# A change to a kernel

A Trainium2 kernel in Tile. Each change is traced through the code before it is run; then its result is given, and at the end why.

## The inputs

The reference program's inputs, by name, type and shape:

~~~text
L0_attn_hidden_states: float32 [8, 512, 256]
L0_attn_attention_mask: float32 [4, 256]
L0_attn_rel_embeddings: float32 [128, 256]
L0_attn_Wq: float32 [256, 256]
L0_attn_bq: float32 [256]
L0_attn_Wk: float32 [256, 256]
L0_attn_bk: float32 [256]
L0_attn_Wv: float32 [256, 256]
L0_attn_bv: float32 [256]
L0_attn_Wo: float32 [256, 256]
L0_attn_bo: float32 [256]
L0_attn_ln_scale: float32 [256]
L0_attn_ln_bias: float32 [256]
L0_ffn_W1: float32 [1024, 256]
L0_ffn_b1: float32 [1024]
L0_ffn_W2: float32 [256, 1024]
L0_ffn_b2: float32 [256]
L0_ffn_scale: float32 []
L1_attn_Wqkv: float32 [768, 256]
L1_attn_bqkv: float32 [768]
L1_attn_Wproj: float32 [256, 256]
L1_attn_bproj: float32 [256]
L1_ffn_router_weight: float32 [32, 256]
L1_ffn_router_bias: float32 [32]
L1_ffn_gate_w: float32 [32, 128, 256]
L1_ffn_up_w: float32 [32, 128, 256]
L1_ffn_down_w: float32 [32, 256, 128]
L1_ffn_shared_gate_w: float32 [256, 256]
L1_ffn_shared_up_w: float32 [256, 256]
L1_ffn_shared_down_w: float32 [256, 256]
~~~

## The kernel

This version passes the check below. Parts that the changes do not touch are left out, as marked.

~~~python
from collections import deque
from contextlib import ExitStack
from functools import partial
import numpy as np
import concourse.bass as bass
import concourse.tile as tile
from concourse import mybir
from concourse._compat import with_exitstack
from concourse.masks import make_identity
F32 = mybir.dt.float32
I32 = mybir.dt.int32
U32 = mybir.dt.uint32
# ... lines 13 to 15 left out
PSUM = bass.MemoryType.PSUM
DRAM = bass.MemoryType.DRAM
P = 128
B, S, H = 8, 512, 256
NT = S // P
NK = H // P
NH, HD = 16, 16
NG = 4
NC = NG // 2
W = 256
WIN = 3 * P
NSHIFT = 4
AHEAD = 5
SCALE = 1.0 / float(np.sqrt(np.float32(48.0)))
FF = 1024
NF = FF // P
NE = 32
# ... lines 33 to 40 left out
def _batch_norm_stats(nc, pool, tiles, eps, mhalf):
    n = len(tiles)
    mv = pool.tile([P, n, 2], F32, tag=f"mv{n}", name="mv")
    for i, t in enumerate(tiles):
        st = pool.tile([P, 6], F32, tag="bnst", name="st", bufs=4)
        nc.vector.bn_stats(st, t)
        nc.vector.bn_aggr(mv[:, i, :], st)
    var = pool.tile([P, n], F32, tag=f"var{n}", name="var")
    nc.vector.tensor_scalar(var, mv[:, :, 1], eps, None, ALU.add)
# ... lines 50 to 58 left out
        on = self.pattern[self.n % len(self.pattern)]
# ... lines 60 to 64 left out
def _transpose_rows(nc, psum, evac, outT, tiles, ident):
    n = len(tiles)
    for k in range(NK):
        pt = psum.tile([P, S], F32, tag="misc", name="pt")
        for i, t in enumerate(tiles):
            nc.tensor.transpose(pt[:, i * P : (i + 1) * P], t[:, k * P : (k + 1) * P], ident)
        evac(outT[:, k, :], pt[:, : n * P])
def _l0_attention(nc, tc, a, x, ident, mhalf, carry, prefetch):
    with ExitStack() as ctx:
# ... lines 74 to 86 left out
        posw = carry.tile([P, 2, NG, W], F32, tag="w2", name="pos")
        posc, posp = posw[:, 0], posw[:, 1]
# ... lines 89 to 97 left out
        def busy(n, w):
            idle = misc("idle")
            for _ in range(n):
                nc.tensor.matmul(idle, w[:, :P], w[:, :S], start=True, stop=True)
        def turn(b, k):
            pt = misc("pt")
            for t in range(NT):
                nc.tensor.transpose(pt[:, t * P : (t + 1) * P], xns[b % 3][:, t, k * P : (k + 1) * P], ident)
            evac(xnT[:, k, :], pt)
        now = -1
        shift = [dram.tile([4 * P, 2 * W], F32, tag=f"shift{n}", name=f"shift{n}") for n in range(NSHIFT)]
# ... lines 109 to 111 left out
        for p in range(2):
            for i, width in ((0, S + 2 * P), (1, S + 3 * P)):
                w = wp.tile([P, 2, width], F32, tag=f"winc{i}{p}", name="winc")
                cleared.append(w)
                winc[2 * i + p], winc[2 * (NT - 1 - i) + p] = w[:, :, :S], w[:, :, width - S :]
        def values(b, t):
# ... lines 118 to 123 left out
            for o in range(2):
                s = slice(o * H // 2, (o + 1) * H // 2)
                nc.vector.tensor_tensor(
                    vs[b % 2][:, t, o, :, HD * o : HD * o + HD], by_head(pv[:, s]), by_head(rows["bv"][:, s]), ALU.add
# ... lines 128 to 136 left out
                            w[:, k, 4 * g : 4 * g + 4, :].rearrange("p h e -> p (h e)"),
                            xnT[:, k, :],
                            start=k == 0,
                            stop=k == NK - 1,
                        )
                    return
                if n == 0:
                    sm[b, g] = [sb.tile([P, S], F32, tag=f"sm{m}", name=f"sm{m}") for m in range(4)]
                for m in (n, n + 1):
                    nc.scalar.activation(sm[b, g][m], pqs[n], AF.Identity, bias=bias[:, m, g : g + 1], scale=scale)
            return [partial(half, wq, 0, -SCALE), partial(half, wk, 2, 1.0)]
        first = projection(0, 0)
        with tc.tile_pool(name="a_pos", bufs=1) as pp:
            b_rows = {n: pp.tile([P, NH, 32], F32, tag=n, name=n) for n in ("bq", "bk")}
            relT = pp.tile([P, NK, P], F32, tag="relT", name="relT")
            oh = pp.tile([P, 2, W], F32, tag="oh", name="oh")
            tail = pp.tile([P, 2], F32, tag="tail", name="tail")
            nc.sync.dma_start(wk.rearrange("p k h e -> p k (h e)"), a["wk_pad"].rearrange("(k p) m -> p k m", p=P))
            nc.sync.dma_start(relT, a["relT"].rearrange("(k p) m -> p k m", p=P))
            nc.scalar.dma_start(b_rows["bk"].rearrange("p h e -> p (h e)"), a["bk_pad"].partition_broadcast(P))
            nc.sync.dma_start(wq.rearrange("p k h e -> p k (h e)"), a["wq_pad"].rearrange("(k p) m -> p k m", p=P))
            nc.scalar.dma_start(b_rows["bq"].rearrange("p h e -> p (h e)"), a["bq_pad"].partition_broadcast(P))
            nc.sync.dma_start(oh, a["onehot"].rearrange("t p w -> p t w"))
            nc.scalar.dma_start(tail, a["tail"])
            nc.sync.dma_start(wv, a["wv"].rearrange("(k p) m -> p k m", p=P))
            for name in ("bv", "bo", "ln_scale", "ln_bias"):
# ... lines 163 to 170 stand in the diff
                nc.sync.dma_start(d.rearrange("(p q) w -> p (q w)", p=P), zeros)
            nc.sync.dma_start(wo, a["wo_rows"].rearrange("(g p) m -> p g m", p=P))
            for name in ("bo", "ln_scale", "ln_bias"):
                nc.sync.dma_start(rows[name], a[name].partition_broadcast(P))
            for b in range(1, 5):
                load(b)
            def normalized(pool, b):
                stats = []
                def measure(t):
                    stats.append(_batch_norm_stats(nc, pool, [x[b][:, i, :] for i in (t, t + 1)], 1e-5, mhalf))
                def norm(t):
                    for i in range(2):
                        _normalize(nc, xns[b % 3][:, t + i, :], x[b][:, t + i, :], *stats[t // 2], i)
                return [partial(f, t) for f in (measure, norm) for t in (0, 2)]
            ready = normalized(pp, 0)
            measure, norm = ready[:2], ready[2:]
            def position_keys(lhsT, out):
                ps = misc("pk_ps")
                keys = ps[:, :H].rearrange("p (h d) -> p h d", d=HD)
                for k in range(NK):
                    nc.tensor.matmul(keys, lhsT(k), wk[:, k, :, :HD], start=k == 0, stop=k == NK - 1)
                nc.vector.tensor_tensor(
                    out, keys, b_rows["bk"][:, :, :HD], ALU.add
                )
            pk = pp.tile([P, NH, 32], F32, tag="pk", name="pk")
            ends = []
            def products():
                for (w, name), e0 in (((wq, "bq"), HD), ((wk, "bk"), HD + 2)):
                    for n, f in enumerate(ends):
                        e = e0 + n
                        for part in (w[:, 0], w[:, 1], b_rows[name]):
                            prod = pp.tile([P, NH, HD], F32, tag="prod", name="prod", bufs=4)
                            nc.gpsimd.tensor_tensor(prod, part[:, :, :HD], f, ALU.mult)
                            nc.vector.tensor_reduce(
                                part[:, :, e : e + 1].rearrange("p h e -> p (h e)"), prod, AX.X, ALU.add
# ... lines 206 to 208 left out
            def bias_columns(n, name, e):
# ... lines 210 to 212 left out
                for g in range(NG):
                    c = NG * n + g
                    nc.tensor.matmul(
                        pb[:, c : c + 1],
                        row[:, 4 * g : 4 * g + 4, :].rearrange("p h e -> p (h e)"),
                        ident[:, 0:1],
# ... lines 219 to 221 left out
            with tc.manual_schedule():
# ... lines 223 to 225 left out
                busy(3, zeros)
                measure[0]()
                for n, c in enumerate((P - 1, 0)):
                    f = pp.tile([P, NH, HD], F32, tag=f"end{n}", name=f"end{n}")
                    position_keys(lambda k: relT[:, k, c : c + 1].to_broadcast([P, P]), f)
                    ends.append(f)
# ... lines 232 to 239 left out
                for g in range(NG):
                    for t, dst in ((0, posc), (1, posp)):
                        pe = ps_a.tile([P, S], F32, tag="psa", name="pe")
                        nc.tensor.matmul(
                            pe[:, :W], pk[:, 4 * g : 4 * g + 4, :].rearrange("p h e -> p (h e)"), oh[:, t, :], start=True, stop=True
                        )
                        nc.scalar.mul(dst[:, g, :], pe[:, :W], (1.0, -SCALE)[t])
                for t, dst in ((0, posc), (1, posp)):
                    nc.vector.tensor_copy(
                        dst[:, :, W - 1], tail[:, t : t + 1].to_broadcast([P, NG])
                    )
                for _ in range(3):
                    next(some)
                turn(0, 0)
                turn(0, 1)
                values(0, 0)
                values(0, 1)
                bias_columns(0, "bq", HD + 2)
                bias_columns(1, "bq", HD + 3)
                for _ in some:
                    pass
                values(0, 2)
                values(0, 3)
                first[0](0)
                bias_columns(2, "bk", HD)
                bias_columns(3, "bk", HD + 1)
                first[1](0)
                flat = bias.rearrange("p n g -> p (n g)")
                nc.vector.tensor_scalar(flat[:, : 2 * NG], pb[:, : 2 * NG], -SCALE, None, ALU.mult)
                nc.vector.tensor_copy(flat[:, 2 * NG :], pb[:, 2 * NG : 4 * NG])
                for w in cleared[3:]:
                    nc.vector.memset(w, 0.0)
        sb = pool("a_sb", 2)
        ctx_ps = ps_c.tile([P, S], F32, tag="ctx", name="ctx_ps")
        def near(i):
            lo, hi = max(0, i - 1), min(NT, i + 2)
# ... lines 276 to 282 stand in the diff
            def whole(f):
                f(0)
                f(1)
            return [partial(whole, f) for f in projection(b, g)]
        def heads(p):
            return [slice(32 * r, 32 * r + 32) for r in (2 * p, 2 * p + 1)]
        def strips(u, between=None):
            b, g, i, p = steps[u]
            s = sm[b, g]
            pas = [ps_a.tile([P, S], F32, tag="psa", name="pa") for j in range(2)]
            for t, (src, pos) in enumerate(((s[0], posc), (s[2], posp))):
                for pa, rs in zip(pas, heads(p)):
                    nc.tensor.matmul(
                        pa[:, t * W : (t + 1) * W], src[rs, i * P : (i + 1) * P], pos[rs, g, :], start=True, stop=True
                    )
                if t == 0 and between is not None:
                    between()
# ... lines 300 to 312 stand in the diff
            )
            wc = winc[u % (2 * NT)]
            wk_ = sb.tile([P, 2, WIN], F32, tag="winp", name="winp", bufs=8)
            def read():
                lo, hi, c0, c1 = near(i)
                for t, dst in ((1, wk_[:, :, c0:c1]), (0, wc[:, :, lo * P : hi * P])):
                    nc.sync.dma_start(
                        dst,
                        bass.AP(
                            d.tensor,
                            d.offset + t * 2 * W * P + P + c0,
# ... lines 324 to 338 stand in the diff
            s = sm[b, g]
            scs = [ps_s.tile([P, S], F32, tag="pss", name="sc") for j in range(2)]
            cut = i * P
            def part(side_, c0, c1):
                for sc, rs in zip(scs, heads(p)):
                    nc.tensor.matmul(
                        sc[:, c0:c1], s[side_][rs, cut : cut + P], s[2 + side_][rs, c0:c1], start=c0 == 0, stop=False,
                        skip_group_check=True,
# ... lines 347 to 365 stand in the diff
            low = sb.tile([P, 1], F32, tag="low", name="low", bufs=6)
            nc.vector.tensor_tensor_reduce(e, sc, wins[n][0][:, j, :], 1.0, -LOW, ALU.add, ALU.min, low)
            r = 2 * p + j
            r = 2 * r + g % 2
            nc.scalar.activation(e, e, AF.Exp, bias=low, scale=-1.0, accum_out=totals[b, g // 2][:, i, r : r + 1])
            return e
        def turned(es):
            banks = [ps_t.tile([P, S], F32, tag="pst", name="et_ps") for _ in range(2)]
            for j, e in enumerate(es):
                for m in range(NT):
                    for f, bank in enumerate(banks):
                        rs, c = slice(64 * f, 64 * f + 64), (j * NT + m) * 64
                        nc.tensor.transpose(bank[:, c : c + 64], e[rs, m * P : (m + 1) * P], ident[rs, rs])
            et = sb.tile([P, 2, 2, NT, 64], F32, tag="et", name="et", bufs=4)
            for f, bank in enumerate(banks):
                nc.vector.tensor_copy(et[:, f].rearrange("p j m q -> p (j m q)"), bank)
            return [et[:, :, j] for j in range(2)]
        def weigh(n, ets, part):
            b, g, i, _ = steps[n]
            odd = g % 2 == 1
            for m in range(2 * part, 2 * part + 2):
                for r, et in enumerate(ets):
                    nc.tensor.matmul(
                        ctx_ps[32 * r : 32 * r + 32, i * P : (i + 1) * P],
                        vs[b % 2][:, m, g % 2, g // 2 * 4 + r, :],
                        et[:, :, m, :],
                        start=m == 0 and i == 0 and not odd,
                        stop=m == NT - 1 and odd,
                        skip_group_check=True,
# ... lines 395 to 400 left out
            nc.vector.reciprocal(rec, totals.pop((b, g // 2)))
            wide = sb.tile([P, NT, P], F32, tag="wide", name="wide", bufs=1)
            nc.gpsimd.tensor_copy(
                wide.rearrange("p i (r e) -> p i r e", e=HD), rec.unsqueeze(3).to_broadcast([P, NT, 8, HD])
            )
            quotients[b].append(partial(divide, b, c, wide))
        def divide(b, c, wide):
            spread = ps_m.tile([P, S], F32, tag="misc", name="spread")
            for i in range(NT):
                nc.tensor.transpose(spread[:, i * P : (i + 1) * P], wide[:, i, :], ident)
            nc.vector.tensor_tensor(c, c, spread, ALU.mult)
            cns[b].append(c)
        def finish(b):
            xn = xns[b % 3]
            stats = []
            def out(t, bank, pool):
                po = bank("po")
# ... lines 418 to 421 left out
                nc.vector.tensor_tensor(xn[:, t, :], xn[:, t, :], po[:, :H], ALU.add)
                nc.gpsimd.tensor_tensor(xn[:, t, :], xn[:, t, :], rows["bo"], ALU.add)
            def measure(t, bank, pool):
                stats.append(_batch_norm_stats(nc, pool, [xn[:, i, :] for i in (t, t + 1)], 1e-7, mhalf))
            def norm(first, bank, pool):
                for t in (first, first + 1):
                    _normalize(nc, xn[:, t, :], xn[:, t, :], *stats[first // 2], t - first)
                    nc.gpsimd.tensor_tensor(xn[:, t, :], xn[:, t, :], rows["ln_scale"], ALU.mult)
                    nc.gpsimd.tensor_tensor(xn[:, t, :], xn[:, t, :], rows["ln_bias"], ALU.add)
                    nc.gpsimd.tensor_tensor(x[b][:, t, :], x[b][:, t, :], xn[:, t, :], ALU.add)
            return [*[partial(out, t) for t in range(NT)], *[partial(f, t) for f in (measure, norm) for t in (0, 2)]]
        plan, quotients = {}, {b: deque() for b in range(B)}
        def slot(steps, fs):
            for n, f in zip(steps, fs):
                plan.setdefault(n, []).append(f)
        for b in range(B):
# ... lines 438 to 441 left out
            done = finish(b)
            if b + 1 == B:
                rest.extend(done)
                continue
            slot((n + 36, n + 37, n + 38, n + 39, n + 40, n + 41, n + 48, n + 49), [partial(f, misc, sb) for f in done])
            slot((n + 24, n + 25), project(b + 1, 0))
            slot(range(n + 26, n + 30), [partial(values, b + 1, t) for t in range(NT)])
            slot((n + 20, n + 22), [partial(turn, b + 1, k) for k in range(NK)])
            slot((n - 8, n - 7, n, n + 1) if b else (0, 1, 8, 9), normalized(sb, b + 1))
        with tc.manual_schedule():
            for f in first:
                f(1)
            for u in range(AHEAD):
                strips(u)
                if u >= 2:
                    load(3 + u)
                if u < AHEAD - 1:
                    busy(1, posc[:, 0:2].rearrange("p g w -> p (g w)"))
            es, ets = None, deque()
            for now in range(len(steps) + 3):
                n = now
                if n < len(steps):
                    b, g, i, p = steps[n]
                    if (i, p) == (0, 0):
                        if g % 2 == 0:
                            totals[b, g // 2] = sb.tile([P, NT, 8], F32, tag="totals", name="totals", bufs=2)
                    scs, parts = products(n)
                    parts.pop(0)()
                    more = parts.pop() if parts else None
                    if n + AHEAD < len(steps):
                        strips(n + AHEAD, more)
# ... lines 473 to 494 stand in the diff
                    f(misc, sb)
            for n in sorted(plan):
                for f in plan[n]:
                    f()
    return rest
class _FFN:
    def __init__(self, nc, tc, a, x, ident, mhalf, carry, dram, rows):
        self.nc, self.tc, self.a, self.x, self.ident, self.mhalf = nc, tc, a, x, ident, mhalf
        self.carry, self.rows = carry, rows
        self.evac = _Evacuate(nc)
        self.b1 = carry.tile([P, NF], F32, tag="b1", name="b1")
        self.b2 = carry.tile([P, H], F32, tag="b2", name="b2")
        self.scale = carry.tile([P, 1], F32, tag="scale", name="scale")
        self.token_rows = [dram.tile([16, H], F32, tag=f"token_rows{n}", name=f"token_rows{n}") for n in range(2)]
        self.xn, self.xnT, self.stats, self.w = {}, {}, {}, {}
    def constants(self, *_):
        nc, a = self.nc, self.a
        nc.sync.dma_start(self.b1, a["b1_col"])
        nc.sync.dma_start(self.b2, a["b2"].partition_broadcast(P))
        nc.sync.dma_start(self.scale, a["lora_scale"].partition_broadcast(P))
    def load(self, *_):
        nc, a = self.nc, self.a
        self.w1 = self.carry.tile([P, NK, FF], F32, tag="w1", name="w1")
        nc.sync.dma_start(self.w1, a["w1T"].rearrange("(k p) m -> p k m", p=P))
    def load2(self, *_):
# ... lines 520 to 533 left out
    def measure(self, b, bank, pool):
# ... lines 535 to 537 left out
    def norm(self, b, bank, pool):
# ... lines 539 to 549 left out
    def spread_first(self, *_):
        self.first = self.even_rows(0, 0, self.carry, "xn2")
    def spread(self, b, pool):
        even = [self.even_rows(b, 0, pool, "even0") if b else self.first, self.even_rows(b, 1, pool, "even1")]
# ... lines 554 to 556 left out
    def turn(self, b, k, bank, pool):
# ... lines 558 to 561 left out
        pt = bank("pt")
        for t in range(NT):
            nc.tensor.transpose(pt[:, t * P : (t + 1) * P], self.xn[b][:, t, k * P : (k + 1) * P], self.ident)
# ... lines 565 to 568 left out
    def fold(self, b, n):
        nc = self.nc
        even, w1, w2 = self.w[b]
        for i in range(4):
            if n < 2:
                cols = slice(i * H, (i + 1) * H)
                nc.vector.scalar_tensor_tensor(
                    w1[:, n, cols], even[0][:, i, :], self.odd[:, n, i : i + 1], self.w1[:, n, cols], ALU.mult, ALU.add
                )
            else:
                view = lambda w: w.rearrange("p (r q) o -> p q r o", q=2)[:, n - 2, :, i * 64 : (i + 1) * 64]
                nc.vector.scalar_tensor_tensor(
# ... lines 581 to 585 left out
                    ALU.add,
                )
    def run(self, rest, after):
        nc, tc, x, rows = self.nc, self.tc, self.x, self.rows
        with ExitStack() as ctx:
# ... lines 591 to 597 left out
            def bank(name):
# ... lines 599 to 608 left out
            def output(b, t):
# ... lines 610 to 614 left out
                nc.vector.tensor_tensor(x[b][:, t, :], x[b][:, t, :], po[:, :H], ALU.add)
            def fill(n):
                part = slice(n * NS // B, (n + 1) * NS // B)
                to = rows.rearrange("(s p) c -> p s c", p=P)[:, part]
                filled.append(nc.sync.dma_start(to, empty.unsqueeze(1).to_broadcast([P, NS // B, ROW])))
            def number():
                with nc.allow_non_contiguous_dma(reason="a column of rows"):
                    filled.append(
                        nc.sync.dma_start(
                            rows.rearrange("(s p) c -> p s c", p=P)[:, :, H : H + 1].bitcast(I32), spare.unsqueeze(2)
                        )
                    )
            with tc.manual_schedule():
# ... lines 628 to 632 left out
                for b in range(B):
                    hT = sb.tile([P, NF, S], F32, tag="hT", name="hT")
                    for f in range(NF):
                        hidden(b, f)
                        if rest:
                            rest.pop(0)(bank, sb)
                        if f == 1:
                            for t in range(NT):
                                nc.gpsimd.tensor_tensor(x[b][:, t, :], x[b][:, t, :], self.b2, ALU.add)
# ... lines 642 to 651 left out
                        if f == 0:
                            self.measure(b + 1, bank, sb)
                        elif f == 2:
                            self.norm(b + 1, bank, sb)
# ... lines 656 to 659 left out
                        elif f in (4, 5):
                            self.turn(b + 1, f - 4, bank, sb)
# ... lines 662 to 671 left out
class _L1Inputs:
# ... lines 673 to 694 left out
    def norm(self, u):
        rstd, shift = self.stats.pop(u)
# ... lines 697 to 703 left out
        self.engine, self.last = engine, None
# ... lines 705 to 709 left out
def _l1(nc, tc, a, x, out, ident, mhalf, rows, results, filled, inputs, early):
    U = B
    seen = lambda u: 4 if u % 4 < 2 else 8
    with ExitStack() as ctx:
        pool = lambda name, bufs, **kw: ctx.enter_context(tc.tile_pool(name=name, bufs=bufs, **kw))
        routing, attention = ExitStack(), ExitStack()
        wp = routing.enter_context(tc.tile_pool(name="m_w", bufs=1, side="right"))
        sb = routing.enter_context(tc.tile_pool(name="m_sb", bufs=2, side="right"))
# ... lines 718 to 721 left out
        ps_o = routing.enter_context(tc.tile_pool(name="m_pso", bufs=1, space=PSUM))
# ... lines 723 to 726 left out
        for half in range(2):
            s = slice(half * P, (half + 1) * P)
# ... lines 729 to 734 left out
            shared.append((gate, up, down))
# ... lines 736 to 741 left out
        for name, width in (("earlier", P), ("pages", 2)):
            consts[name] = wp.tile([P, width], F32, tag=name, name=name)
            nc.sync.dma_start(consts[name], a[name])
        rb, before, earlier, pages = (consts[n] for n in ("router_bias", "before", "earlier", "pages"))
        dest = wp.tile([P, NB, TOPK], I32, tag="dest", name="dest")
        nc.sync.dma_start(dest, a["dest"])
        ones = wp.tile([P, P], F32, tag="ones", name="ones")
        nc.gpsimd.memset(ones, 1.0)
# ... lines 750 to 759 left out
        def after(ins, others):
            info = mybir.DependencyInfo(mybir.DependencyClass.Sync, mybir.DependencyReason.DATA)
            for o in others:
                tc.add_manual_dep(ins.ins, o.ins.name, info, reason="rows of DRAM")
        def scatter(group, to, index, source, last):
            ins = nc.gpsimd.indirect_dma_start(
                to, bass.IndirectOffsetOnAxis(ap=index, axis=0), source, None, bounds_check=last
            )
            tc.declare_no_dep(ins.ins, group=group, reason="rows are distinct")
            tc.add_to_no_dep_group(group, ins.ins)
            if group == "results":
                tc.declare_no_dep(ins.ins, group="gathers", reason="rows gathered are finished")
            if group == "rows":
                after(ins, filled)
            scattered[group].append(ins)
            return ins
        waiting = deque()
        def pace(free=False):
            for _ in range(min(2, len(waiting))):
                ins = waiting.popleft()()
                if not free:
                    after(ins, [vec.last])
        def busy(n, behind=()):
            idle = quick("idle")
            for _ in range(n):
                ins = nc.tensor.matmul(idle, inputs.wqkv[:, 0, :P], inputs.wqkv[:, 1, :S], start=True, stop=True)
                if behind:
                    after(ins, behind)
                    behind = ()
# ... lines 789 to 793 left out
        prods, sums, sc, softs, values, turned = {}, {}, {}, {}, {}, {}
        def biases():
            pb = slow("pbias")
            for c in range(NK):
                nc.tensor.matmul(
                    pb[:, :H], inputs.bcol[:, 4 + c : 5 + c].to_broadcast([P, P]), inputs.wproj[:, c, :],
                    start=c == 0, stop=c == NK - 1,
                )
            vec.tensor_tensor(inputs.bproj, inputs.bproj, pb[:, :H], ALU.add)
        def turn1(u, c):
# ... lines 804 to 806 left out
            for t in range(NT):
                nc.tensor.transpose(pt[:, t * P : (t + 1) * P], inputs.xl[u][:, t, c * P : (c + 1) * P], ident)
# ... lines 809 to 836 left out
        def multiplied(u, m):
# ... lines 838 to 840 left out
            vec.tensor_tensor(
                p, two(q[u]), two(k[n])[:, :, r, :].unsqueeze(2).to_broadcast([P, NK, 2, S // 2]), ALU.mult
            )
        def summed(u, g):
            ps = quick("ps")
            for c in range(NK):
                for j in range(4):
                    nc.tensor.matmul(
# ... lines 849 to 853 left out
                        skip_group_check=True,
# ... lines 855 to 857 left out
        def scored(u, g):
            if g == 0:
                sc[u] = ap.tile([P, 8, NT * NH], F32, tag="sc", name="sc")
            pt = quick("pts")
            for t in range(NT):
                nc.tensor.transpose(pt[:, t * P : (t + 1) * P], sums[u, g][:, t * P : (t + 1) * P], ident)
            nc.scalar.copy(
                sc[u][:, 4 * g : 4 * g + 4, :].rearrange("p j (t h) -> p t j h", h=NH),
                pt.rearrange("p (t j e) -> p t j e", t=NT, e=32)[:, :, :, :NH],
            )
        def softmax1(u):
            s = sc[u][:, : seen(u), :]
            top = ap.tile([P, NT * NH], F32, tag="top", name="top")
            vec.tensor_reduce(top, s.rearrange("p m c -> p c m"), AX.X, ALU.max)
            vec.tensor_tensor(s, s, top.unsqueeze(1).to_broadcast([P, seen(u), NT * NH]), ALU.subtract)
            nc.scalar.activation(s, s, AF.Exp, scale=HD**-0.5)
        def softmax2(u):
            s = sc[u][:, : seen(u), :]
            total = ap.tile([P, NT * NH], F32, tag="total", name="total")
            vec.tensor_reduce(total, s.rearrange("p m c -> p c m"), AX.X, ALU.add)
            vec.reciprocal(total, total)
            vec.tensor_tensor(s, s, total.unsqueeze(1).to_broadcast([P, seen(u), NT * NH]), ALU.mult)
        def weighted(u, m):
            n, r = of_row(u, m)
            values[u, m] = w = ap.tile([P, NT, H], F32, tag="value", name="value", bufs=3)
            vec.tensor_tensor(
                w.rearrange("p (r t) (h d) -> p r (t h) d", r=2, d=HD),
                v[n][:, 2 * r : 2 * r + 2, :].rearrange("p t (h d) -> p (t h) d", d=HD)
                .unsqueeze(1).to_broadcast([P, 2, 2 * NH, HD]),
                sc[u][:, m, :].rearrange("p (r c) -> p r c", r=2).unsqueeze(3).to_broadcast([P, 2, 2 * NH, HD]),
                ALU.mult,
            )
        def gathered(u, m):
            if m == 0:
                turned[u] = [ps_o.tile([P, S], F32, tag=f"pso{c}", name=f"ao{c}") for c in range(NK)]
            w, last = values.pop((u, m)), m == seen(u) - 1
            for c, ps in enumerate(turned[u]):
                for t in range(NT):
                    nc.tensor.matmul(
                        ps[:, t * P : (t + 1) * P],
                        w[:, t, c * P : (c + 1) * P],
                        ident,
                        start=m == 0 and t == 0,
                        stop=last,
                        is_transpose=True,
                        skip_group_check=True,
                    )
            if last:
                aoT = ap.tile([P, NK, S], F32, tag="aoT", name="aoT")
                for c, ps in enumerate(turned[u]):
                    nc.scalar.copy(aoT[:, c, :], ps)
                turned[u] = aoT
# ... lines 910 to 912 left out
        def biased(u):
            for r in range(2):
                two = two_tiles(u, r)
                nc.gpsimd.tensor_tensor(two, two, inputs.bproj.unsqueeze(1).to_broadcast([P, 2, H]), ALU.add)
        def projected(u, r):
            po = slow("po")
            for j in range(2):
                t = 2 * r + j
                for c in range(NK):
                    nc.tensor.matmul(
                        po[:, j * H : (j + 1) * H],
                        turned[u][:, c, t * P : (t + 1) * P],
# ... lines 925 to 929 left out
            vec.tensor_tensor(two, two, po, ALU.add)
# ... lines 931 to 933 left out
        def norm2(u):
            mv, rstd = stats.pop(u)
# ... lines 936 to 944 left out
        def turn2(u):
            xT[u] = (sb if u + 1 < U else keep).tile([P, NK, S], F32, tag="xT", name="xT", bufs=1)
            for c in range(NK):
                pt = quick("pt2")
                for t in range(NT):
                    nc.tensor.transpose(pt[:, t * P : (t + 1) * P], xn[u][:, t, c * P : (c + 1) * P], ident)
# ... lines 951 to 962 left out
        def route(u):
            scores = scores_of.pop(u)
            sfc = sb.tile([P, NT, NE], F32, tag="sfc", name="sfc", bufs=1)
            vec.tensor_tensor(sfc, scores, rb.unsqueeze(1).to_broadcast([P, NT, NE]), ALU.add)
# ... lines 967 to 971 left out
            vec.tensor_tensor(grp.rearrange("p t g -> p (t g)"), best[:, :, 0], best[:, :, 1], ALU.add)
            other = grp.unsqueeze(2).to_broadcast([P, NT, 4, 4])
            mine = grp.unsqueeze(3).to_broadcast([P, NT, 4, 4])
            over = sb.tile([P, NT, 4, 4], F32, tag="over", name="over", bufs=1)
            same = sb.tile([P, NT, 4, 4], F32, tag="same", name="same", bufs=1)
            vec.tensor_tensor(over, other, mine, ALU.is_gt)
            vec.tensor_tensor(same, other, mine, ALU.is_equal)
            vec.tensor_tensor(
                same.rearrange("p t g o -> p t (g o)"),
                same.rearrange("p t g o -> p t (g o)"),
                before.unsqueeze(1).to_broadcast([P, NT, 16]),
                ALU.mult,
            )
            vec.tensor_tensor(over, over, same, ALU.add)
            rank = sb.tile([P, NT, 4], F32, tag="rank", name="rank", bufs=1)
            vec.tensor_reduce(rank, over, AX.X, ALU.add)
# ... lines 988 to 991 left out
            vec.tensor_tensor(
                tmp[:, :, :NE].rearrange("p t (g e) -> p t g e", e=8),
                sfc.rearrange("p t (g e) -> p t g e", e=8),
                rank.unsqueeze(3).to_broadcast([P, NT, 4, 8]),
# ... lines 996 to 1006 left out
            for t in range(NT):
                i = NT * u + t
                vec.tensor_tensor(past[:, i + 1, :], past[:, i, :], sel[:, t, :], ALU.add)
# ... lines 1010 to 1012 left out
            vec.tensor_reduce(total, w, AX.X, ALU.add)
            vec.tensor_scalar(total, total, 1e-20, None, ALU.add)
            vec.reciprocal(total, total)
            chosen[u] = sel, w, total
        def count(u):
            ps = slow("pc")
            nc.tensor.matmul(ps[:NE, :1], past[:, NT * (u + 1), :], ones[:, :1], start=True, stop=True)
            yield
            whole = sb.tile([NE, 1], I32, tag="whole", name="whole")
            vec.tensor_scalar(whole, ps[:NE, :1], float(P - 1), None, ALU.add)
            vec.tensor_scalar(whole, whole, -P, None, ALU.bitwise_and)
            vec.tensor_copy(room[:, u + 1 : u + 2], whole)
            more = sb.tile([NE, 1], F32, tag="more", name="more")
            vec.tensor_tensor(more, room[:, u + 1 : u + 2], room[:, u : u + 1], ALU.subtract)
            mores[u] = more
        def take(u):
            ps, more = slow("pb"), mores.pop(u)
            base = ps[:NE, :1]
            nc.tensor.matmul(base, earlier[:NE, :NE], more, start=True, stop=False)
            nc.tensor.matmul(base, ones[:NE, :NE], room[:, u : u + 1], start=False, stop=True)
# ... lines 1033 to 1037 left out
            vec.tensor_tensor(tab[:, 3:4], base, more, ALU.add)
# ... lines 1039 to 1042 left out
        def send(u):
            (sel, w, share), tab = chosen.pop(u), tabs.pop(u)
# ... lines 1045 to 1047 left out
            for i in range(4):
                nc.tensor.matmul(by[:, i, :], tab[:, i : i + 1].to_broadcast([NE, P]), ident[:NE, :NE], start=True, stop=True)
            nc.tensor.matmul(pk, earlier, sel, start=True, stop=False)
            nc.tensor.matmul(pk, ones, past[:, NT * u : NT * u + NT, :], start=False, stop=True)
            yield
            over = lambda i: rule[:, i, :].unsqueeze(1).to_broadcast([P, NT, NE])
# ... lines 1054 to 1059 left out
            vec.tensor_tensor(key, key, pk, ALU.add)
            vec.scalar_tensor_tensor(key, key, 1.0, over(0), ALU.add, ALU.add)
# ... lines 1062 to 1068 left out
            vec.tensor_tensor(
                eq,
                key.unsqueeze(2).to_broadcast([P, NT, TOPK, NE]),
                top[:, :, :TOPK].unsqueeze(3).to_broadcast([P, NT, TOPK, NE]),
                ALU.is_equal,
            )
            vec.tensor_tensor(eq, eq, w.unsqueeze(2).to_broadcast([P, NT, TOPK, NE]), ALU.mult)
            weight = sb.tile([P, NT, TOPK], F32, tag="weight", name="weight", bufs=1)
            vec.tensor_reduce(weight, eq, AX.X, ALU.add)
            vec.scalar_tensor_tensor(
                pay[:, :, :, H + 1], weight, ROUTE_SCALE, share.unsqueeze(2).to_broadcast([P, NT, TOPK]), ALU.mult, ALU.mult
            )
            vec.tensor_copy(pay[:, :, :, H].bitcast(I32), dest[:, NT * u : NT * u + NT, :])
            for t in range(NT):
                for i in range(TOPK):
                    waiting.append(
# ... lines 1085 to 1101 left out
        def add_shared(u, r):
# ... lines 1103 to 1115 left out
            vec.tensor_tensor(two, two, po, ALU.add)
        def experts():
            far = sb.tile([P, 2, B * NE], F32, tag="eq", name="far", bufs=1)
            vec.tensor_tensor(
                far,
                pages.unsqueeze(2).to_broadcast([P, 2, B * NE]),
                bounds.rearrange("p b e -> p (b e)").unsqueeze(1).to_broadcast([P, 2, B * NE]),
# ... lines 1123 to 1125 left out
            vec.tensor_reduce(index, far, AX.X, ALU.add)
            ps = slow("pe")
            for c, width in enumerate((P, NS - P)):
                nc.tensor.matmul(
                    ps[:, c * P : c * P + width],
                    index[:, c : c + 1].to_broadcast([P, P]),
                    ident[:, :width],
# ... lines 1133 to 1138 left out
        def at(time, f, *args):
            events.append((time, len(events), partial(f, *args)))
        def hop(f, *args, first, then):
            made = []
            def begin():
                made.append(f(*args))
                next(made[0])
            at(first, begin)
# ... lines 1147 to 1158 left out
        def attend(u, t):
# ... lines 1160 to 1171 left out
            if u in WAITS:
                at(t + when[2][0] + 1.39, busy, WAITS[u])
            if u >= U - 2:
                at(t + 7.89, busy, 3)
# ... lines 1176 to 1180 left out
        def routed(u, t, n):
            at(t + 0.2, measure2, u)
            at(t + 5.0, norm2, u)
            if u + 1 == U:
                at(t + 8.19, busy, 4)
# ... lines 1186 to 1190 left out
            if u + 2 == U:
                late_shared.append(u)
# ... lines 1193 to 1198 left out
            hop(count, u, first=t + 23.4 + late / 2, then=t + 25.0 + late)
            if u + 2 != U:
                at(t + (30.9 if rear else 19.6 if n == 8 else 18.9), gated, u, 0)
            hop(take, u, first=t + 26.0 + late, then=t + 27.8 + late)
# ... lines 1203 to 1206 left out
            hop(send, u, first=t + 28.0 + late, then=t + 30.5 + late * 1.8)
            for r in range(2 if u + 2 != U else 0):
                hop(add_shared, u, r, first=t + 32.6 + late + r, then=t + 36.5 + late * 2 + 0.7 * r)
# ... lines 1210 to 1229 left out
        with tc.manual_schedule():
            while events and events[0][0] < start[U]:
                events.pop(0)[2]()
# ... lines 1233 to 1238 left out
        with tc.manual_schedule():
# ... lines 1240 to 1251 left out
            for ins in scattered["rows"][-5::2]:
                busy(2, [ins])
# ... lines 1254 to 1259 left out
        def fetch(s):
            r = tp.tile([P, ROW], F32, tag="r", name="r", bufs=TILES + 3)
            ins = nc.sync.dma_start(r, rows[s * P : (s + 1) * P, :])
            after(ins, scattered["rows"][-16:])
            return r
        def numbers(s):
            _, found = nc.values_load_multi_w_load_instructions(
# ... lines 1267 to 1270 left out
                skip_runtime_bounds_check_because="all but the bits of an expert's number are masked out",
            )
            return dict(enumerate(found, s))
        def spread(r):
            pt = ps_r.tile([P, S], F32, tag="psr", name="ptr")
            for k in range(NK):
                nc.tensor.transpose(pt[:, k * P : (k + 1) * P], r[:, k * P : (k + 1) * P], ident)
# ... lines 1278 to 1291 left out
        def turned_hidden(hid):
            pt = ps_t.tile([P, S], F32, tag="pst", name="pth")
            nc.tensor.transpose(pt[:, :P], hid, ident)
# ... lines 1295 to 1304 left out
        def gather(u, t, sent):
# ... lines 1306 to 1308 left out
            ins = nc.sync.dma_start(
# ... lines 1310 to 1312 left out
            tc.declare_no_dep(ins.ins, group="results", reason="its results are those sent")
            tc.add_to_no_dep_group("gathers", ins.ins)
            after(ins, sent)
        def add(b, t, part):
            w = z[b, t]
            if part == 0:
                nc.vector.tensor_tensor(w[:, :2, :], w[:, :2, :], w[:, 2:, :], ALU.add)
            else:
                to = _halves(x, b)[t]
                nc.vector.tensor_tensor(to, to, w[:, part - 1, :], ALU.add)
# ... lines 1323 to 1330 left out
        def finish(b, s):
            sent = scattered["results"][-16:]
            for t in range(NT):
                beside.setdefault(s + 3 + 3 * t, []).append(partial(gather, b, t, sent))
                for part in range(3):
                    beside.setdefault(s + 8 + 3 * t + part, []).append(partial(add, b, t, part))
            for r in range(2):
                beside.setdefault(s + 22 + r, []).append(partial(put, b, (r,)))
        with tc.manual_schedule():
            tiles, which, rTs, made, hidTs = {}, {}, {}, {}, {}
            weights = lambda s: store[:, bass.ds(which[s], 1), :].rearrange("p e c -> p (e c)")
            for s in range(TILES):
                tiles[s] = fetch(s)
            for s in range(-3, NS):
# ... lines 1345 to 1348 left out
                if 0 <= s + 2 < NS:
                    if (s + 2) % 8 == 0:
                        which.update(numbers(s + 2))
                    made[s + 2] = expert_hidden(weights(s + 2), rTs.pop(s + 2))
                if 0 <= s + 1 < NS:
                    hidTs[s + 1] = turned_hidden(made.pop(s + 1))
                if s < 0:
                    continue
                result(weights(s), tiles.pop(s), hidTs.pop(s))
                for f in beside.pop(s, []):
# ... lines 1359 to 1367 left out
            for t in range(NT):
                for part in range(3):
                    add(B - 1, t, part)
                put(B - 1, t)
@with_exitstack
def decoder_kernel(ctx: ExitStack, tc: tile.TileContext, a: dict, out: bass.AP):
    nc = tc.nc
    keep = ctx.enter_context(tc.tile_pool(name="keep", bufs=1))
    x = []
    for b in range(B):
        x.append(keep.tile([P, NT, H], F32, tag=f"x{b}", name=f"x{b}"))
    nc.scalar.dma_start(x[0], a["x"][0].rearrange("(t p) c -> p t c", p=P))
    ident = keep.tile([P, P], F32, tag="ident", name="ident")
    make_identity(nc, ident)
# ... lines 1382 to 1386 left out
    with ExitStack() as carried:
        carry = carried.enter_context(tc.tile_pool(name="carry", bufs=1))
        ffn = _FFN(nc, tc, a, x, ident, mhalf, carry, dram, rows)
        rest = _l0_attention(nc, tc, a, x, ident, mhalf, carry, ffn.prefetch())
        with tc.tile_pool(name="early", bufs=1, side="right") as early:
            inputs = _L1Inputs(nc, tc, a, x, mhalf, early)
            filled = ffn.run(rest, inputs)
            carried.close()
            _l1(nc, tc, a, x, out, ident, mhalf, rows, results, filled, inputs, early)
def _buckets(r):
    d = np.abs(r)
    d = np.where(d < 32, 31, d)
    far = np.ceil(np.log(d / 32) / np.log(127 / 32) * 31 - 1e-6) + 32
    return np.where(d <= 32, d, far * np.sign(r)).astype(np.int64)
def _constants():
    onehot = np.zeros((2, P, W), np.float32)
    j = np.arange(W - 1)
    for t, r in enumerate((127 - j, j - 127)):
        place = 64 - _buckets(-r) if t else 64 + _buckets(r)
        onehot[t, np.clip(place, 0, 127), j] += 1.0
        onehot[t, np.where(r > 0, 127, 0), j] -= 1.0
    m = np.arange(P)
    tail = np.zeros((P, 2), np.float32)
    for e, t, value in ((HD, 0, 1.0), (HD + 1, 0, -1.0), (HD + 2, 1, -SCALE), (HD + 3, 1, SCALE)):
        tail[m % 32 == e, t] = value
    i = np.arange(4)
    heads = np.zeros((P, NK, 32), np.float32)
    for k in range(NK):
        heads[m, k, NH // NK * k + m // HD] = 1.0
    tiles = np.arange(NB).reshape(B // 2, 2, 2, 2).transpose(2, 0, 1, 3).reshape(NB)
    before = (i[None, :] < i[:, None]).astype(np.float32).reshape(16)
# ... lines 1418 to 1424 stand in the diff
        "earlier": np.triu(np.ones((P, P), np.float32), 1),
        "dest": (
            (P * tiles[None, :, None] + m[:, None, None]) * TOPK + np.arange(TOPK)
        ).astype(np.int32),
        "spare": (NTOK * TOPK + P * np.arange(NS)[None, :] + m[:, None]).astype(np.int32),
    }
def _spread(w):
    out = np.zeros((*w.shape[:-1], NH, 32), w.dtype)
    out[..., :HD] = w.reshape(*w.shape[:-1], NH, HD)
    return out.reshape(*w.shape[:-1], NH * 32)
def _odd_last(w):
    return w.reshape(-1, NC, 2, H // NG).transpose(0, 2, 1, 3).reshape(w.shape)
def _experts(gate, up, down):
    first = np.concatenate([gate, up], axis=1).transpose(0, 2, 1).reshape(NE, NK, P, H).transpose(0, 2, 1, 3)
    return np.concatenate([first.reshape(NE, P, NK * H), down.transpose(0, 2, 1)], axis=2)
def _layout(v):
    return {
        "x": v["L0_attn_hidden_states"],
        "wq_pad": _spread(v["L0_attn_Wq"]),
        "wk_pad": _spread(v["L0_attn_Wk"]),
        "wv": _odd_last(v["L0_attn_Wv"]),
        "wo_rows": v["L0_attn_Wo"].reshape(NC, 2, 4, HD, H).transpose(0, 2, 1, 3, 4).reshape(H, H),
        "bq_pad": _spread(v["L0_attn_bq"]),
        "bk_pad": _spread(v["L0_attn_bk"]),
        "bv": _odd_last(v["L0_attn_bv"]),
        "bo": v["L0_attn_bo"],
# ... lines 1451 to 1470 left out
def kernel(**inputs):
# ... lines 1472 to 1475 left out
    for name, v in _layout({k: np.asarray(v) for k, v in inputs.items()}).items():
        v = np.ascontiguousarray(v)
# ... lines 1478 to 1484 left out
~~~

## The check

Each version is built for the chip and then run in the instruction-level simulator with its race detector on. The run must end, and the outputs must be finite and agree with the reference within bounds. A version can fail by a data race, a semaphore race, a deadlock, NaN or inf, wrong values, a read of memory that it has not written, or a refusal by the build. The simulator fills memory that was never written with NaN and refuses most reads of bytes that still belong to an earlier tile. Tile gives a tile its slot at its first write; tiles of one tag take their slots in the order in which the code first writes them, while other ready work may be reordered; a deadlock over slots is found when the kernel is built.

## Change 1, to the kernel above

~~~diff
--- before.py
+++ after.py
@@ -163,8 +163,7 @@
                 rows[name] = (wp if name == "bv" else carry).tile([P, H], F32, tag=name, name=name)
             nc.sync.dma_start(rows["bv"], a["bv"].partition_broadcast(P))
             aside = wp.tile([P, 2, P], F32, tag="aside", name="aside")
-            nc.sync.dma_start(aside[:, 0, :], a["later"])
-            nc.sync.dma_start(aside[:, 1, :], a["earlier"])
+            nc.sync.dma_start(aside, a["aside"])
             zeros = pp.tile([P, 8 * W], F32, tag="zeros", name="zeros")
             nc.gpsimd.memset(zeros, 0.0)
             for d in shift:
@@ -276,7 +275,7 @@
             return lo, hi, (lo - i + 1) * P, (hi - i + 1) * P
         steps = [(b, g, i, p) for b in range(B) for g in range(NG) for i in range(NT) for p in range(2)]
         wins, totals = {}, {}
-        reads, adds = [], []
+        reads = []
         cns = {b: [] for b in range(B)}
         rest = []
         def project(b, g):
@@ -300,13 +299,15 @@
             st = sb.tile([P, 4, W], F32, tag="strip", name="strip", bufs=3)
             for j in range(2):
                 nc.scalar.copy(st[:, 2 * j : 2 * j + 2, :].rearrange("p t w -> p (t w)"), pas[j])
-            own = sb.tile([P, 2, 2, P], F32, tag="own", name="own", bufs=3)
+            own = sb.tile([P, 2, 2, P], F32, tag="own", name="own", bufs=2)
             nc.gpsimd.tensor_tensor(
                 own,
-                aside.unsqueeze(2).to_broadcast([P, 2, 2, P]),
-                st[:, :, W - 1 : W].rearrange("p (j t) o -> p t j o", t=2).to_broadcast([P, 2, 2, P]),
+                aside.unsqueeze(1).to_broadcast([P, 2, 2, P]),
+                st[:, :, W - 1 : W].rearrange("p (j t) o -> p j t o", t=2).to_broadcast([P, 2, 2, P]),
                 ALU.mult,
             )
+            nearer = st.rearrange("p (j t) (h r) -> p j (t h) r", t=2, h=2)[:, :, 0:4:3, :]
+            nc.gpsimd.tensor_tensor(nearer, nearer, own, ALU.add)
             d = shift[u % NSHIFT]
             nc.sync.dma_start(
                 bass.AP(d.tensor, d.offset + P + 1, [[2 * W, P], [2 * W * P, 4], [1, W - 1]]), st[:, :, : W - 1]
@@ -324,15 +325,9 @@
                             [[2 * W - 1, P], [4 * W * P, 2], [1, c1 - c0]],
                         ),
                     )
-            def add():
-                for t, dst in ((1, wk_[:, :, P : 2 * P]), (0, wc[:, :, i * P : (i + 1) * P])):
-                    nc.gpsimd.tensor_tensor(dst, dst, own[:, t], ALU.add)
             reads.append(read)
-            adds.append(add)
             if len(reads) > 1:
                 reads.pop(0)()
-            if len(adds) > 2:
-                adds.pop(0)()
             wins[u] = wc, wk_
         def products(n):
             b, g, i, p = steps[n]
@@ -347,19 +342,28 @@
                     )
             parts = [partial(part, side_, c0, c1) for side_, c0, c1 in ((0, 0, cut), (1, cut, S)) if c0 < c1]
             return scs, parts
-        def near_keys(n, j, sc):
+        def near_keys(n, scs, swap, behind=()):
             i = steps[n][2]
             lo, hi, c0, c1 = near(i)
+            done = []
             for m in range(lo, hi):
-                nc.tensor.matmul(
-                    sc[:, m * P : (m + 1) * P],
-                    wins[n + 2 * (m - i)][1][:, j, (i - m + 1) * P : (i - m + 2) * P],
-                    ident,
-                    start=False,
-                    stop=m == hi - 1,
-                    is_transpose=True,
-                    skip_group_check=True,
-                )
+                for k in range(2):
+                    j, rs = k ^ swap, slice(64 * k, 64 * k + 64)
+                    c = m * P + 64 * k
+                    ins = nc.tensor.matmul(
+                        scs[j][:, c : c + 64],
+                        wins[n + 2 * (m - i)][1][rs, j, (i - m + 1) * P : (i - m + 2) * P],
+                        ident[rs, rs],
+                        start=False,
+                        stop=(m, swap) == (hi - 1, 1),
+                        is_transpose=True,
+                        skip_group_check=True,
+                    )
+                    for o in behind:
+                        info = mybir.DependencyInfo(mybir.DependencyClass.Sync, mybir.DependencyReason.DATA)
+                        tc.add_manual_dep(ins.ins, o.ins.name, info, reason="halves of the array, one bank")
+                    behind, done = (), [*done[-1:], ins]
+            return done
         def weights(n, j, sc):
             b, g, i, p = steps[n]
             e = sb.tile([P, S], F32, tag="e", name="e", bufs=4)
@@ -473,22 +477,23 @@
                     else:
                         if more is not None:
                             more()
-                        for todo in (reads, adds):
-                            if todo:
-                                todo.pop(0)()
-                    new = []
-                    for j in range(2):
-                        near_keys(n, j, scs[j])
-                        new.append(weights(n, j, scs[j]))
-                if n <= len(steps):
-                    if es:
-                        ets.extend(turned(es))
-                    es = new
+                        if reads:
+                            reads.pop(0)()
+                    first = near_keys(n, scs, 0)
                 if n % 2 and len(ets) >= 4:
                     four = [ets.popleft() for _ in range(4)]
                     weigh(n - 3, four, 0)
                 elif n % 2 == 0 and n >= 4:
                     weigh(n - 4, four, 1)
+                else:
+                    busy(1, posc[:, 0:2].rearrange("p g w -> p (g w)"))
+                if n < len(steps):
+                    near_keys(n, scs, 1, first)
+                    new = [weights(n, j, scs[j]) for j in range(2)]
+                if n <= len(steps):
+                    if es:
+                        ets.extend(turned(es))
+                    es = new
                 for f in plan.pop(n, ()):
                     f()
                 for f in prefetch.get(n - len(steps), ()):
@@ -1418,7 +1423,7 @@
     return {
         "onehot": onehot,
         "tail": tail,
-        "later": np.tril(np.ones((P, P), np.float32), -1),
+        "aside": np.stack([(m + m[:, None] >= 127) * (m < 127), m + m[:, None] < 127], 1).astype(np.float32),
         "before": before,
         "heads": heads,
         "pages": (P * (m[:, None] + P * np.arange(2))).astype(np.float32),
~~~

### Trace

1. Hunks in order.
 - `aside` [P,2,P] is now loaded by one DMA from `a["aside"]`.
 - The list `adds` is gone.
 - `own` becomes [P,j,t,P] with bufs 2. It is added on GpSimd into `nearer`, a view of `st`, before the store to `shift`.
 - The adds into `winp`/`winc` are gone.
 - `near_keys` now makes 64-row transposes, in two passes (`swap`) over both `scs` banks. A manual dependency joins the passes.
 - The main loop runs pass 0, then `weigh` or `busy`, then pass 1, `weights` and `turned`.
 - The constant `later` is replaced by `aside`.

2. Shapes of the new GpSimd operands.
 - `st` is [P,4,256] with index 2j+t, since `st[:, 2 * j : 2 * j + 2, :]` is filled from `pas[j]`.
 - The split "(j t) (h r)" gives t a step of 256 and h a step of 128, so (t h) merges with step 128.
 - `0:4:3` picks 0 and 3: t=0 columns 0..127 and t=1 columns 128..255. `nearer` is [P,2,2,128], the same as `own`.
 - `aside.unsqueeze(1)` broadcasts over j, and the scalar column is viewed as p j t o. Everything lies in SBUF, which GpSimd may use.

3. Does `nearer` overwrite column W-1 before `own` has read it? `own` is computed first, and the second instruction reads `own`, so Tile orders them. Column 255 is r=127 of t=1, where `m + m[:, None] < 127` is never true, so it only gets +0. It is not stored anyway (`: W - 1`). Each core works on its own 16 partitions, and no partition is crossed.

4. Do the masks select the same elements as before?
 - The store puts strip column w at DRAM column P+1+w. The read has row step 2W-1 from P+c0, so window column X on row p holds w = X-p-1.
 - In the own block X=P+r, hence w = 127+r-p.
 - The old t=0 mask was r<p with r>=0, hence 127-p <= w < 127. The new one is `(m + m[:, None] >= 127) * (m < 127)`, the same set.
 - The old t=1 mask was r>p with r<=127, hence 128 <= w <= 254-p. With w=128+r', the new `r'+p < 127` gives w <= 254-p, the same set.
 - Neighbouring blocks use w < 127-p or w > 254-p, so they are untouched. The values agree.

5. Constant and name. `np.stack(..., 1)` gives [P,2,P], which matches the tile. `earlier` stays for `_l1`. The lines that bind the constants to `a` are left out, and no printed line reads `later` any more.

6. Removed adds. `reads` alone now fills `winp`/`winc`. At n the code needs `wins[n+2]`. Its read is issued when strip n+3 is made, at trip n-2. In the tail each trip from n=123 pops one remaining read, and the only one left, for u=127, goes at n=123 before its first use at n=125. `winp` bufs 8: with strip n+5 made, `near_keys(n)` needs n-2 at the earliest, so the tiles n-2 to n+5 fit the eight slots. No read precedes its write.

7. Reordered loop.
 - `turned(es)` now follows `weigh`. Turned at n=1 and n=2 add two entries each, so n=3 finds exactly 4 and calls `weigh(0)`; n=4 does part 1.
 - A middle trip n=5 finds those of trips 3 and 4. At the end, n=127 and n=128 supply four for n=129, and n=130 does part 1.
 - Trips 0, 1 and 2 reach the `else` and call `busy`, whose operand was already used that way.
 - `new` at n=128 is stale, but `es` is not used afterwards.
 - `et` with bufs 4 has no more live tiles than before.
 - `first` is rebound only after `for f in first: f(1)` has run.

8. The transposes. `wins[...][rs, j, 128 columns]` with `ident[rs, rs]` gives [128,64] at column m*P+64k, which is where those rows landed before. Over swap 0 and 1 each (j,k) is written once. An fp32 transpose accumulates onto the products. The products' `start` at c0==0 cleared the bank, and the parts fill all 512 columns. The form matches the one in `turned`.

9. Do two row halves meet in one bank? Pass 0 sends k=0 to `scs[0]` and k=1 to `scs[1]`; pass 1 swaps them. `done` keeps the last transpose of each half, and the first instruction of pass 1 gets a Sync dependency on both. Later ones follow in PE queue order behind that wait. Matmuls complete in program order, so earlier trips are covered. The dependency points backwards, so it makes no cycle.

10. What of the products before pass 0? For p=1 they write `scs[0]` from rows 64-95, and then k=0 writes `scs[0]` from rows 0-63. No manual dependency stands there.
 - In a middle trip such as i=1, n odd, the strips of u=n+5 use rows 0-31 and 32-63. Two come before `more` and two after, 256 columns each on the same rows. Pass 0 on rows 0-63 therefore starts after about 512 columns, against 128 and then 384 for the two parts of the product.
 - At n=123 there are no strips: `more()` runs and k=0 can follow at once.
 - For p=0, k=0 shares rows 0-63 with both products, so it follows them.

11. Is the n=123 case a conflict? The Trainium skill's PSUM page reports the collision for different row tiles of one tiling mode. Here a 32-row tile is followed by a 64-row tile, a change of mode, which that measurement does not cover. The tiling guide quoted there warns about row tiles in general, so the place stays open.

12. Weighing. Masks, shapes, slots and the `weigh` counts all agree, and no value fault or deadlock appears. The riskiest access is the pass 0 transposes against the p=1 products in one bank. Between the two halves, `behind` closes the hazard; between the modes only queue order stands. The forecast is a pass, with a PSUM bank conflict as the main alternative.

Verdict before the run: it passes the check (chance of passing: 62 in 100).

### Result

The version failed with a data race.

~~~text
PsumBankConflict: PSUM bank conflict (core 0): PE WRITE(sc_454) and the earlier PE WRITE(sc_454) both use PSUM bank 3, partitions 0-31, and nothing orders them: the earlier instruction is PE instruction #87 and engine PE is only synchronized with PE instructions through #77. PSUM collision: two Tensor Engine matmuls from different row tiles (stationary operands at SBUF partitions 64 and 0, tiling mode 64x128) write the same PSUM bank quadrant (partitions 0-127 and 0-127) without ordering. The PE array runs different row tiles of one tiling mode concurrently; on trn2 this is NRT error 1004 (PSUM_COLLISION) at 4 or more fp32 columns per matmul and silently wrong sums at 1-2 columns.
Prior Instruction I-476 :  PE Matmult out=[dt.float32@sc_454_set+192:[[512, 128], [1, 64]]] in=[dt.float32@ident_67_set+8256:[[128, 64], [1, 64]], dt.float32@winp_410_set+49536:[[768, 64], [1, 128]]] start_tensor_calc=False stop_tensor_calc=False is_transpose=True tile_size=(64, 128) tile_position=(64, 0) 
Current Instruction I-479 :  PE Matmult out=[dt.float32@sc_454_set:[[512, 128], [1, 64]]] in=[dt.float32@ident_67_set:[[128, 64], [1, 64]], dt.float32@winp_376_set+512:[[768, 64], [1, 128]]] start_tensor_calc=False stop_tensor_calc=False is_transpose=True tile_size=(64, 128) tile_position=(0, 0) 
~~~

## Trying a fix

I-476 reads `winp_410` at 49536 = 64*768+384: row 64, j=1, column 0, output column 192, so k=1, m=1, the last of pass 0 at n=0. I-479 reads `winp_376` at 512 = 384+128: row 0, j=1, output column 0, so k=0, m=0, the first of pass 1. Both write `scs[1]`, from row tiles 64 and 0 of one mode. `done` ends with I-476, so `behind` names it, yet PE is synchronized through #77 only, short of #87: the PE-to-PE manual dependency brought no wait, against step 9. The two passes of `near_keys` set this off. A repair can supply a wait on completed transposes. A small Vector copy after pass 0, waited on by pass 1, does that through two cross-engine dependencies and keeps the 64-row transposes.

~~~diff
--- before.py
+++ after.py
@@ -364,5 +364,12 @@
                         tc.add_manual_dep(ins.ins, o.ins.name, info, reason="halves of the array, one bank")
                     behind, done = (), [*done[-1:], ins]
-            return done
+            if swap:
+                return done
+            gate = sb.tile([P, 1], F32, tag="gate", name="gate")
+            passed = nc.vector.tensor_copy(gate, ident[:, 0:1])
+            info = mybir.DependencyInfo(mybir.DependencyClass.Sync, mybir.DependencyReason.DATA)
+            for o in done:
+                tc.add_manual_dep(passed.ins, o.ins.name, info, reason="first halves written")
+            return [passed]
         def weights(n, j, sc):
             b, g, i, p = steps[n]
~~~

The Vector copy waits for the last transpose of each half, and the first transpose of pass 1 waits for the copy, so PE is ordered behind #87 in every trip. All dependencies point backwards, so no cycle arises. `gate` takes 4 bytes a partition before padding, in two slots, against the 2048 bytes freed by `own`. Risks are a manual dependency that is dropped here too, and the mode change after the p=1 products, which the message's wording seems to exempt. Chance of passing: 77 in 100.

The patched version passed the check.

The run confirms that manual dependencies through a Vector copy order the two passes for the checker; it was not run on a chip. The patch cures the fault and keeps the 64-row transposes, giving up free overlap: pass 1 now waits for the copy and the Vector work queued before it.

## Why change 1 failed

Tile gives two TensorE instructions that write one tile's bank queue order only, which is not enough across row tiles of one tiling mode; that this also holds for a manual edge is inferred from the message. Before the change each transpose in `near_keys` took all 128 rows with `ident`, so no two of them came from different row tiles.

The Trainium skill's PSUM page reports error 1004 when such writes overlap. Harm here is unclear: a full-height `busy` or `weigh` matmul stands between the passes and may keep them apart; not run.

The trace in hindsight. Step 9 reached the very pair and closed it wrongly: "the first instruction of pass 1 gets a Sync dependency on both. Later ones follow in PE queue order behind that wait." It assumed that a recorded edge becomes a wait even when both ends are on PE. The printed uses of `after` join different engines or a DMA, such as `busy(2, [ins])` behind a scatter, so they vouch for an edge through another engine, as in the patched version, but not for one from PE to PE. The pattern in `turned`, where `for f, bank in enumerate(banks)` gives each 64-row half its own bank, showed the safe form.

"Matmuls complete in program order" holds, but without that wait it does not help: row tiles run concurrently, so completion order leaves overlapping writes.

Step 10 looked at the change of tiling mode, which this message does not blame. For p=0 it spoke only of k=0, but there k=1 writes `scs[1]` from rows 64-127 after products from rows 32-63. The patched version still follows 32-row products with 64-row transposes, and the check accepts it.

Step 12 repeats the error of step 9 with "`behind` closes the hazard". Steps 6, 7, 10 and 11 also took `steps` to have 128 entries. It has 8·4·4·2 = 256, so every tail trip they name lies 128 later (123 is 251, 130 is 258); their conclusions about reads and `weigh` counts hold with the shifted numbers.

To carry over. When a change splits a matmul or transpose into row tiles that write one PSUM bank, do not count a manual dependency between two TensorE instructions as a wait. Check that each row tile of one tiling mode has its own bank, as in `turned`, or that a wait on the earlier write's completion, such as one through another engine, or an explicit drain stands between the writes.
